# A change to a kernel

A Trainium2 kernel in raw Bass. Each change is traced through the code before it is run; then its result is given, and at the end why.

## The inputs

From the reference program:

~~~python
kernel_name = 'mk_xattn_ffn_d1_seqx_r4_7cc1a6'
~~~

The reference program's inputs, by name, type and shape:

~~~text
x: float32 [4, 1024, 256]
ctx_1024: float32 [4, 77, 256]
L0_xattn_w_q: float32 [256, 256]
L0_xattn_b_q: float32 [256]
L0_xattn_w_kv: float32 [512, 256]
L0_xattn_b_kv: float32 [512]
L0_xattn_w_out: float32 [256, 256]
L0_xattn_b_out: float32 [256]
L0_ffn_wg: float32 [256, 8]
L0_ffn_fc1_w: float32 [8, 1024, 256]
L0_ffn_fc1_b: float32 [8, 1024]
L0_ffn_fc2_w: float32 [8, 1024, 256]
L0_ffn_fc2_b: float32 [8, 256]
L0_ffn_ln_gamma: float32 [256]
L0_ffn_ln_beta: float32 [256]
~~~

## The kernel

This version passes the check below. Parts that the changes do not touch are left out, as marked.

~~~python
import concourse.bass as bass
from concourse import mybir
from contextlib import ExitStack
def xattn_moe_kernel(nc, x, ctxT, wqT, bq, wkT, bk, wvT, bv, woT, bo, wg, w1T, b1T, w2, b2, gamma, beta, out):
    f32, f32r, bf16, i32 = mybir.dt.float32, mybir.dt.float32r, mybir.dt.bfloat16, mybir.dt.int32
    ALU, ACT, AX = mybir.AluOpType, mybir.ActivationFunctionType, mybir.AxisListType.X
    ds = bass.ds
    P = 128
    N, D = x.shape
    NT = N // P
    DC = D // P
    _, NB, NK = ctxT.shape
    TPB = NT // NB
    NH, DH = 16, 16
    HH = NH // 2
    KC = HH // 2 * NK
    KH = HH * NK
    NJ = 5
    JW = 124
    JS = JW - 1
    VW = P + HH
    assert JS * (NJ - 1) + JW == KH
    NE, _, HID = w1T.shape
# ... lines 24 to 32 left out
    PAIRS = NT // 2
# ... lines 34 to 40 left out
    def wait(engine, sem, value):
        if not isinstance(value, int) or value > 0:
            engine.wait_ge(sem, value)
    def in_register(engine, value):
        return value if isinstance(value, int) else engine.snap(value)
    def within(t, n):
        return not isinstance(t, int) or 0 <= t < n
# ... lines 48 to 51 left out
    with root:
        def sb(name, shape, dt=f32, where=root):
            return where.enter_context(nc.sbuf_tensor(name, shape, dt))
        X = sb("X", [P, NT, D])
# ... lines 56 to 70 left out
        A = only_attn
        KH_hi = sb("KH_hi", [P, NB * 2 * KH], f32r, A)
        KH_lo = sb("KH_lo", [P, NB * 2 * KH], f32r, A)
        VB = sb("VB", [JW, NB * 2 * NJ * VW], f32, A)
        probs = sb("probs", [P, 2, 2 * KH], f32, A)
        probsT = sb("probsT", [JW, 2 * NJ, P], f32, A)
        wq_hi, wq_lo, wo_hi, wo_lo = (sb(n, [P, DC, D], f32r, A) for n in ("wq_hi", "wq_lo", "wo_hi", "wo_lo"))
        wg_sb = sb("wg_sb", [P, DC, P], f32, A)
        bq_sb, bk_sb = sb("bq_sb", [P, DC], f32, A), sb("bk_sb", [P, DC], f32, A)
        bv_sb, bo_sb = sb("bv_sb", [P, D], f32, A), sb("bo_sb", [P, D], f32, A)
        head_of_feature = sb("head_of_feature", [P, HH], f32, A)
        head_of_row = sb("head_of_row", [JW, NJ, HH], f32, A)
# ... lines 83 to 100 left out
        S = ExitStack()
        ctx_sb = sb("ctx_sb", [P, DC, NB * NK], f32, S)
        kT = sb("kT", [P, DC, NB * NK], f32, S)
        kT_hi, kT_lo = sb("kT_hi", [P, DC, NB * NK], f32r, S), sb("kT_lo", [P, DC, NB * NK], f32, S)
        v_sb = sb("v_sb", [NK, NB, D], f32, S)
        key_of_row = sb("key_of_row", [NK, HH, NK], f32, S)
        wq_sb, wk_sb, wv_sb, wo_sb = (sb(n, [P, DC, D], f32, S) for n in ("wq_sb", "wk_sb", "wv_sb", "wo_sb"))
# ... lines 108 to 136 left out
        w2_hi, w2_lo = sb("w2_hi", [P, 2, HJ, D], f32r, M), sb("w2_lo", [P, 2, HJ, D], f32r, M)
        b2_sb = sb("b2_sb", [P, NE, D], f32, M)
        xg = sb("xg", [P, 2, 2, D], f32, M)
# ... lines 140 to 142 left out
        y_sb = sb("y_sb", [P, 2, 2, D], f32, M)
# ... lines 144 to 149 left out
        res = sb("res", [P, NT, D], f32, C)
        z = sb("z", [P, NT, D], f32, C)
# ... lines 152 to 154 left out
        banks = root.enter_context(nc.psum_tensor("banks", [P, 8, 512], f32))
        PT, PV, TR, PJ = 4, 5, 6, 7
        QB, LB = 0, 1
        XT, YB = 4, 5
        for name in (
            "load_small load_wq load_wkv load_wo load_ctx load_wg load_b1 load_b2 load_gb load_w1 load_w2 trash_zeroed gates_stored "
            "cleared half_made ident_made masks_made wg_cleared zero_made v_ones_made k_lo_made route_consts "
            "rstd1_made x_biased rstd2_made xn1_centred xn2_centred xn2_made column_made b1_copied w_lo_made beta_added rstd3_made z_scaled "
            "kT_made xn1T_hi_made q_hi_made pT_made probs_made valsT_hi_made xn2T_made logits_made router_exp row_made "
            "xT_hi_made h_made y_scaled w_hi_made z_made "
            "kT_done v_done v_rows_done xn1T_done q_done scores_done pT_done pv_done valsT_done out_done "
            "xn2T_done logits_done counted placed rows_transposed fc1_done fc2_done "
            "kT_split v_made v_placed k_hi_made wq_split wo_split st1_made mv1_made var1_made xn1_made "
# ... lines 168 to 170 left out
        ).split():
            sems[name] = root.enter_context(nc.semaphore(name))
        def sem(name):
            return sems[name]
        def dma_sem(name):
            return root.enter_context(nc.semaphore(name))
        load_x = [dma_sem(f"load_x{i}") for i in range(4)]
        load_small, load_wq, load_wkv, load_wo = sem("load_small"), sem("load_wq"), sem("load_wkv"), sem("load_wo")
        load_ctx, load_wg, load_b1, load_b2 = sem("load_ctx"), sem("load_wg"), sem("load_b1"), sem("load_b2")
        load_gb, load_w1, load_w2 = sem("load_gb"), sem("load_w1"), sem("load_w2")
        xn_stored = [dma_sem(f"xn_stored{u}") for u in range(2)]
        gathered = [dma_sem(f"gathered{u}") for u in range(2)]
        scattered = [dma_sem(f"scattered{u}") for u in range(2)]
        load_gate = [dma_sem(f"load_gate{u}") for u in range(2)]
# ... lines 185 to 194 stand in the diff
            for i in (PAIRS - 2, PAIRS - 1, PAIRS):
                step(i, 0)
                step(i, 1)
            step(PAIRS + 1, 0)
        def expert_steps(engine, step):
            for c in range(SPE):
                step(0, c)
            with engine.Fori(0, 3) as g:
                for c in range(SPE, 3 * SPE):
                    step(g, c)
            for c in range(7 * SPE, NST + 3):
                step(0, c)
        def combine_steps(engine, step):
            for c in range(RING):
                step(0, c)
            with engine.Fori(1, NG // RING) as j:
                for c in range(RING):
                    step(j, c)
            for c in range(4):
                step(NG // RING, c)
        def batch_of(t):
            if isinstance(t, int):
                return t // TPB
            return nc.s_assert_within(t >> 3, 0, NB - 1,
                                      skip_runtime_bounds_check_because="t is a token tile of the loop, below 32")
        EARLY, LATE = slice(0, NT - 4), slice(NT - 4, NT)
        def within_st(g, c):
            return not isinstance(g, int) or 0 <= 10 * g + c < NST
# ... lines 223 to 228 left out
        def _(sp):
            sp.dma_start(ctx_sb[:], ctxT.rearrange("(c p) b k -> p c (b k)", p=P)).then_inc(load_ctx, 16)
            sp.dma_start(wk_sb[:], wkT.rearrange("(c p) o -> p c o", p=P)).then_inc(load_wkv, 16)
            sp.dma_start(X[:, 0:4, :], x_t[:, 0:4, :]).then_inc(load_x[0], 16)
            sp.dma_start(wv_sb[:], wvT.rearrange("(c p) o -> p c o", p=P)).then_inc(load_wkv, 16)
            sp.dma_start(wq_sb[:], wqT.rearrange("(c p) o -> p c o", p=P)).then_inc(load_wq, 16)
            for n, (a, b) in enumerate(((4, 12), (12, 22), (22, NT))):
                sp.dma_start(X[:, a:b, :], x_t[:, a:b, :]).then_inc(load_x[n + 1], 16)
            sp.dma_start(wo_sb[:], woT.rearrange("(c p) o -> p c o", p=P)).then_inc(load_wo, 16)
# ... lines 238 to 240 left out
            sp.dma_start(sum_rows[N:N + 4 * P, :].rearrange("(q p) d -> p q d", p=P),
                         zero_row[:].unsqueeze(1).to_broadcast([P, 4, D])).then_inc(sem("trash_zeroed"), 16)
            sp.dma_start(gamma_sb[:], row(gamma)).then_inc(load_gb, 16)
            sp.dma_start(beta_sb[:], row(beta)).then_inc(load_gb, 16)
            def store_xn(i, u):
                if within(2 * i + u - 3, NT):
                    sp.wait_ge(sem("xn2_made"), 2 * i + u - 2)
                    for rows in (xn_t, sum_t):
                        sp.dma_start(rows[:, ds(2 * i + u - 3, 1), :].rearrange("p a d -> p (a d)"),
                                     xn2[:, 1 - u, :]).then_inc(xn_stored[1 - u], 16)
            attention_steps(sp, store_xn)
            sp.wait_ge(sem("logits_made"), NT)
            sp.dma_start(b2_sb[:], b2.rearrange("(a e) d -> a e d", a=1).to_broadcast([P, NE, D])).then_inc(load_b2, 16)
# ... lines 254 to 262 left out
            for g in range(NG + 6):
                if within(g, NG):
                    c, t = g % RING, slice(g * GT, (g + 1) * GT)
                    wait(sp, load_res[c], 16 * (g // RING))
# ... lines 267 to 273 left out
        def _(pool):
            g = nc.gpsimd
            g.memset(ident[:], 0.0).then_inc(sem("cleared"), 1)
            g.memset(key_of_row[:], 0.0).then_inc(sem("cleared"), 1)
            g.memset(head_of_feature[:], 1.0).then_inc(sem("cleared"), 1)
            g.memset(head_of_row[:], 1.0).then_inc(sem("cleared"), 1)
            g.memset(minus_half[:], -0.5).then_inc(sem("half_made"), 1)
            pool.wait_ge(sem("cleared"), 4)
            g.affine_select(out=ident[:], in_=ident[:], compare_op=ALU.not_equal, fill=1.0, base=0,
                            pattern=[[-1, P]], channel_multiplier=1).then_inc(sem("ident_made"), 1)
            g.affine_select(out=key_of_row[:], in_=key_of_row[:], compare_op=ALU.not_equal, fill=1.0, base=0,
                            pattern=[[0, HH], [-1, NK]], channel_multiplier=1).then_inc(sem("masks_made"), 1)
            g.affine_select(out=head_of_feature[:], in_=head_of_feature[:], compare_op=ALU.is_ge, fill=0.0, base=0,
                            pattern=[[-DH, HH]], channel_multiplier=1).then_inc(sem("cleared"), 1)
            g.affine_select(out=head_of_row[:], in_=head_of_row[:], compare_op=ALU.is_ge, fill=0.0, base=0,
                            pattern=[[JS, NJ], [-NK, HH]], channel_multiplier=1).then_inc(sem("cleared"), 1)
            pool.wait_ge(sem("cleared"), 6)
            g.affine_select(out=head_of_feature[:], in_=head_of_feature[:], compare_op=ALU.is_ge, fill=0.0,
                            base=DH - 1, pattern=[[DH, HH]], channel_multiplier=-1).then_inc(sem("masks_made"), 1)
            g.affine_select(out=head_of_row[:], in_=head_of_row[:], compare_op=ALU.is_ge, fill=0.0,
                            base=NK - 1, pattern=[[-JS, NJ], [NK, HH]], channel_multiplier=-1).then_inc(sem("cleared"), 1)
            pool.wait_ge(sem("cleared"), 7)
            g.memset(head_of_row[0:1, 1:NJ, :], 0.0).then_inc(sem("masks_made"), 1)
            g.memset(wg_sb[:], 0.0).then_inc(sem("wg_cleared"), 1)
            g.memset(zero_row[:], 0.0).then_inc(sem("zero_made"), 1)
            pool.wait_ge(sem("masks_made"), 3)
            vb = VB[:].rearrange("r (b f j w) -> r (b f) j w", f=2, j=NJ, w=VW)
            for bf in range(2 * NB):
                g.tensor_copy(vb[:, bf, :, P:VW], head_of_row[:]).then_inc(sem("v_ones_made"), 1)
            def rstd_first(j):
# ... lines 304 to 317 stand in the diff
            pool.wait_ge(sem("cleared"), 9)
            g.affine_select(out=upper[:], in_=upper[:], compare_op=ALU.is_ge, fill=-1.0, base=0,
                            pattern=[[1, P]], channel_multiplier=-1).then_inc(sem("route_consts"), 1)
            g.memset(keep_going[:, :, 0:1], 0.0).then_inc(sem("route_consts"), 1)
            g.iota(iota_lo[:], pattern=[[1, P]], base=0, channel_multiplier=0,
# ... lines 323 to 331 left out
            g.iota(first_of[:], pattern=[[-1, NE]], base=NE, channel_multiplier=0,
                   allow_small_or_imprecise_dtypes=True).then_inc(sem("route_consts"), 1)
            def bias(j):
                if within(j, PAIRS):
                    pool.wait_ge(sem("xn1_made"), 2 * j + 2)
# ... lines 337 to 343 stand in the diff
                rows = X[:, ds(tile, 1), :].rearrange("p a d -> p (a d)")
                g.tensor_tensor(out, rows, mean.to_broadcast([P, D]), ALU.subtract).then_inc(sem(name), 1)
            def scale(out, rstd, name):
                g.tensor_tensor(out, out, rstd.to_broadcast([P, D]), ALU.mult).then_inc(sem(name), 1)
            def step(i, u):
                t = 2 * i + u
                if u == 1 and within(i + 2, PAIRS):
                    for w in range(2):
                        if w == 0:
                            pool.wait_ge(sem("xn1T_done"), i + 2)
                            pool.wait_ge(sem("rstd1_made"), i + 3)
                        centre(xn1[:, w, :], t + 3 + w, mv1[:, w, 0:1], "xn1_centred")
                    pool.wait_ge(sem("xn1_centred"), 2 * (i + 1))
                    for w in range(2):
                        scale(xn1[:, w, :], rstd1[:, w:w + 1], "xn1_made")
                if within(t - 2, NT):
                    pool.wait_ge(sem("var2_made"), t - 1)
                    g.tensor_tensor(rstd2[:, u:u + 1], var2[:, u:u + 1], minus_half[:, 0:1], ALU.pow)\
                        .then_inc(sem("rstd2_made"), 1)
                    wait(pool, sem("xn2T_done"), t - 3)
                    wait(pool, xn_stored[u], 32 * (i - 1))
                    centre(xn2[:, u, :], t - 2, mv2[:, u, 0:1], "xn2_centred")
                    pool.wait_ge(sem("rstd2_made"), t - 1)
                    pool.wait_ge(sem("xn2_centred"), t - 1)
                    scale(xn2[:, u, :], rstd2[:, u:u + 1], "xn2_made")
                if u == 0:
                    bias(i + 1)
                    rstd_first(i + 2)
            attention_steps(pool, step)
            def gather(st):
                if within(st, NST):
                    u = st % 2
                    wait(pool, sem("rows_transposed"), st - 1)
# ... lines 377 to 380 left out
            def gather_gates(st):
                if within(st, NST):
                    u, k = st % 2, st % (2 * SPE)
                    wait(pool, load_gate[u], 32 * (st // 2))
                    wait(pool, sem("y_scaled"), st + 1 - 2 * SPE)
# ... lines 386 to 389 left out
            def scatter(st):
                if within(st, NST):
                    u = st % 2
                    wait(pool, scattered[1 - u], 32 * ((st + 1) // 2))
                    pool.wait_ge(sem("y_scaled"), st + 1)
                    for q in range(2):
                        g.indirect_dma_start(sum_rows, bass.IndirectOffsetOnAxis(ap=slot_ids[:, st, 1, q:q + 1], axis=0),
                                             y_sb[:, u, q, :], None, bounds_check=N + 4 * P - 1, oob_is_err=False,
                                             compute_op=ALU.add).then_inc(scattered[u], 16)
            def split_quarter(e, n):
                par = e % 2
                wait(pool, sem("fc2_done"), SPE * (e - 1))
                wait(pool, load_w1 if n < 2 else load_w2, 16 * (e + 1))
# ... lines 403 to 406 left out
                g.tensor_tensor(lo, raw, hi.bitcast(f32), ALU.subtract).then_inc(sem("w_lo_made"), 1)
# ... lines 408 to 411 left out
            for k in range(NC // CH):
                pool.wait_ge(sem("onehot_made"), 2 * k + 1)
                wait(pool, sem("placed"), CH * (k - 1))
                g.tensor_tensor(oh_id[:, k % 2, :, 1, :], oh_hi[:, k % 2],
                                col_no[:, k * CH:(k + 1) * CH].unsqueeze(2).to_broadcast([P, CH, NS]), ALU.mult)\
                    .then_inc(sem("column_made"), 1)
            pool.wait_ge(sem("ids_made"), 1)
            for u in range(2):
                pool.wait_ge(xn_stored[u], 32 * PAIRS)
# ... lines 421 to 427 left out
            for st in range(NST + 2):
# ... lines 429 to 431 left out
                if st < NT:
                    g.tensor_tensor(X[:, st, :], X[:, st, :], beta_sb[:], ALU.add).then_inc(sem("beta_added"), 1)
# ... lines 434 to 436 left out
            def combine(j, c):
# ... lines 438 to 442 left out
                if within(s - 2, NG):
                    for q in range(GT):
                        pool.wait_ge(sem("z_made"), GT * (s - 2) + q + 1)
                        zt = z[:, ds((s - 2) * GT + q, 1), :].rearrange("p a d -> p (a d)")
                        g.tensor_tensor(zt, zt, gamma_sb[:], ALU.mult).then_inc(sem("z_scaled"), 1)
            combine_steps(pool, combine)
        @block.scalar
        def _(act):
            a = nc.scalar
            act.dma_start(bq_sb[:], bq).then_inc(load_small, 16)
            act.dma_start(bk_sb[:], bk).then_inc(load_small, 16)
            act.dma_start(bv_sb[:], row(bv)).then_inc(load_small, 16)
            act.dma_start(bo_sb[:], row(bo)).then_inc(load_small, 16)
            act.dma_start(b1_sb[:], b1T).then_inc(load_b1, 16)
            act.wait_ge(sem("wg_cleared"), 1)
            act.dma_start(wg_sb[:, :, 0:NE], wg.rearrange("(c p) e -> p c e", p=P)).then_inc(load_wg, 16)
            act.wait_ge(load_small, 16 * 4)
            for f in range(DC):
                act.wait_ge(sem("kT_done"), f + 1)
                a.activation(kT[:, f, :], banks[:, f, 0:NB * NK], ACT.Identity, bias=bk_sb[:, f:f + 1])\
                    .then_inc(sem("kT_made"), 1)
# ... lines 464 to 479 left out
            def step(i, u):
                t = 2 * i + u
                if isinstance(i, int) and i == PAIRS + 1:
                    router_exp(0, EARLY)
                def probs_transposed(n):
                    if within(t - 1, NT):
                        f, w = n // 2, (3, 2)[n % 2]
                        j0 = NJ * f + 3 * (n % 2)
                        act.wait_ge(sem("pT_done"), 4 * (t - 1) + n + 1)
                        a.activation(probsT[:, j0:j0 + w, :].rearrange("r j q -> r (j q)"),
                                     banks[0:JW, PT, 0:w * P], ACT.Copy).then_inc(sem("pT_made"), 1)
                def exp(f):
                    if within(t, NT):
                        act.wait_ge(sem("shifted"), 2 * t + f + 1)
                        e = probs[:, u, f * KH:(f + 1) * KH]
                        a.activation(e, e, ACT.Exp, scale=SCALE).then_inc(sem("probs_made"), 1)
                probs_transposed(0)
                if within(t - 2, NT):
                    act.wait_ge(sem("valsT_done"), t - 1)
                    a.activation(valsT_hi[:].rearrange("p c q -> p (c q)"), banks[:, TR, 0:256], ACT.Copy)\
                        .then_inc(sem("valsT_hi_made"), 1)
                probs_transposed(1)
                exp(0)
                if u == 0:
                    first_layernorm(i + 1)
                else:
                    queries(i + 1)
                probs_transposed(2)
                exp(1)
                probs_transposed(3)
                if within(t - 3, NT):
                    act.wait_ge(sem("xn2T_done"), t - 2)
                    a.activation(xn2T[:].rearrange("p c q -> p (c q)"), banks[:, TR, 256:512], ACT.Copy)\
                        .then_inc(sem("xn2T_made"), 1)
                    done = in_register(act, t - 2)
                    act.wait_ge(load_wg, 16)
                    act.wait_ge(sem("logits_done"), done)
                    a.activation(logits[:, ds(t - 3, 1), :].rearrange("p a e -> p (a e)"), banks[:, PJ, 256:256 + NE],
                                 ACT.Copy).then_inc(sem("logits_made"), 1)
            attention_steps(act, step)
            router_exp(1, LATE)
            def rows_of_chunk(k):
                act.wait_ge(sem("onehot_made"), 2 * k + 1)
                wait(act, sem("placed"), CH * (k - 1))
                a.activation(oh_id[:, k % 2, :, 0, :], oh_hi[:, k % 2], ACT.Copy, scale=my_row[:, 0:1])\
                    .then_inc(sem("row_made"), 1)
            def split_quarter(e, par, n):
                wait(act, sem("fc2_done"), SPE * (e - 1))
                wait(act, load_w1 if n < 2 else load_w2, 16 * (e + 1))
# ... lines 529 to 552 left out
            def expert_step(gq, c):
                rows_hi(gq, c + 1)
                if within_st(gq, c):
                    st = 10 * gq + c
                    for j in range(HJ):
                        if j % 2 == 0:
                            wait(act, sem("h_lo_made"), 4 * (st - 1) + j // 2 + 1)
# ... lines 560 to 579 left out
        def _(pe):
            t_ = nc.tensor
            def mm3(o, a_hi, a_lo, b_hi, b_lo, first, last):
                t_.matmul(o, a_hi, b_hi, start=first, stop=False)
                t_.matmul(o, a_hi, b_lo, start=False, stop=False)
                return t_.matmul(o, a_lo, b_hi, start=False, stop=last)
            pe.wait_ge(load_ctx, 16)
            pe.wait_ge(load_wkv, 32)
            for f in range(DC):
                for c in range(DC):
                    m = t_.matmul(banks[:, f, 0:NB * NK], wk_sb[:, c, f * P:(f + 1) * P], ctx_sb[:, c, :],
                                  start=(c == 0), stop=(c == DC - 1))
                m.then_inc(sem("kT_done"), 1)
            for b in range(NB):
                for c in range(DC):
# ... lines 595 to 611 stand in the diff
                    for v in range(2):
                        for c in range(DC):
                            m = t_.transpose(banks[:, LB, c * 256 + v * P:c * 256 + (v + 1) * P],
                                             xn1[:, v, c * P:(c + 1) * P], ident[:])
                    m.then_inc(sem("xn1T_done"), 1)
            def queries(j):
                if within(j, PAIRS):
                    pe.wait_ge(sem("xn1T_hi_made"), j + 1)
                    pe.wait_ge(sem("xn1T_lo_made"), j + 1)
                    for f in range(DC):
                        for c in range(DC):
                            fs = slice(f * P, (f + 1) * P)
# ... lines 624 to 639 stand in the diff
                        pe.wait_ge(sem("q_hi_made"), DC * (i + 1))
                        pe.wait_ge(sem("q_lo_made"), DC * (i + 1))
                        wait(pe, sem("shifted"), 2 * (t - 1) + f + 1)
                        if f == 0 and u == 1 and within(i + 1, PAIRS):
                            pe.wait_ge(sem("xn1T_hi_made"), i + 2)
                            pe.wait_ge(sem("xn1T_lo_made"), i + 2)
# ... lines 646 to 650 left out
                def transpose_probs(n):
                    if within(t - 1, NT):
# ... lines 653 to 655 left out
                        wait(pe, sem("pT_made"), 4 * (t - 1) + n)
                        for j in range(j0, j0 + w):
                            m = t_.transpose(banks[0:JW, PT, (j - j0) * P:(j - j0 + 1) * P],
                                             probs[:, 1 - u, f * KH + j * JS:f * KH + j * JS + JW], ident[:])
                        m.then_inc(sem("pT_done"), 1)
                def weigh_values(n):
                    if within(t - 1, NT):
# ... lines 663 to 665 left out
                        if n == 0:
                            wait(pe, sem("vals_made"), t - 1)
                        pe.wait_ge(sem("pT_made"), 4 * (t - 1) + n + 1)
                        for j in range(j0, j0 + w):
                            m = t_.matmul(banks[:, PV, f * VW:(f + 1) * VW], probsT[:, NJ * f + j, :],
                                          VB[:, ds(((2 * b + f) * NJ + j) * VW, VW)],
                                          start=(j == 0), stop=(j == NJ - 1))
# ... lines 673 to 676 left out
                if within(t - 2, NT):
                    pe.wait_ge(sem("vals_made"), t - 1)
                    wait(pe, sem("xn2T_made"), t - 3)
                    for c in range(DC):
                        m = t_.transpose(banks[:, TR, c * P:(c + 1) * P], vals[:, c * P:(c + 1) * P], ident[:])
# ... lines 682 to 685 left out
                if within(i + 1, PAIRS):
# ... lines 687 to 692 left out
                if within(t - 2, NT):
                    pe.wait_ge(sem("valsT_hi_made"), t - 1)
                    pe.wait_ge(sem("valsT_lo_made"), t - 1)
                    wait(pe, sem("logits_made"), t - 3)
                    for c in range(DC):
                        m = mm3(banks[:, PJ, 0:D], valsT_hi[:, c, :], valsT_lo[:, c, :], wo_hi[:, c, :], wo_lo[:, c, :],
# ... lines 699 to 702 left out
                if within(t - 3, NT):
# ... lines 704 to 707 left out
                    for c in range(DC):
                        m = t_.transpose(banks[:, TR, 256 + c * P:256 + (c + 1) * P],
# ... lines 710 to 712 left out
                if within(t - 3, NT):
                    pe.wait_ge(sem("xn2T_made"), t - 2)
                    if within(t - 2, NT):
                        pe.wait_ge(sem("x2_made"), t - 1)
                    for c in range(DC):
                        m = t_.matmul(banks[:, PJ, 256:256 + P], xn2T[:, c, :], wg_sb[:, c, :],
# ... lines 719 to 725 stand in the diff
            t_.matmul(banks[:, 0, :], ones_bf[:], flat, start=True, stop=True).then_inc(sem("counted"), 1)
            t_.matmul(banks[:, 1, :], upper[:], flat, start=True, stop=True).then_inc(sem("counted"), 1)
            for n in range(NC):
                k, w, c = n // CH, n // CH % 2, n % CH
                if c == 0:
                    pe.wait_ge(sem("onehot_made"), 2 * (k + 1))
                    pe.wait_ge(sem("row_made"), k + 1)
                    pe.wait_ge(sem("column_made"), k + 1)
                t_.matmul(banks[:, 2, 0:2 * NS], oh_lo[:, w, c, :], oh_id[:, w, c].rearrange("p a s -> p (a s)"),
                          start=(n == 0), stop=(n == NC - 1)).then_inc(sem("placed"), 1)
            def transpose_rows(gq, c):
                if within_st(gq, c):
# ... lines 738 to 740 left out
                    wait(pe, sem("xT_hi_made"), st)
                    wait(pe, sem("xT_lo_made"), st)
                    for q in range(2):
                        for k in range(DC):
                            m = t_.transpose(banks[:, XT, k * 256 + q * P:k * 256 + (q + 1) * P],
                                             xg[:, u, q, k * P:(k + 1) * P], ident[:])
                    m.then_inc(sem("rows_transposed"), 1)
            def fc1(gq, c):
                if within_st(gq, c):
# ... lines 750 to 755 left out
                    for j in range(HJ):
                        if j % 2 == 0:
                            wait(pe, sem("h_made"), HJ * (st - 1) + j + 2)
# ... lines 759 to 764 left out
            def fc2(gq, c):
                if within_st(gq, c):
# ... lines 767 to 770 left out
                    wait(pe, sem("y_made"), st - 1)
                    for q in range(2):
                        qs = slice(q * P, (q + 1) * P)
                        for j in range(HJ):
                            if q == 0 and j % 2 == 0:
                                pe.wait_ge(sem("h_lo_made"), 4 * st + j // 2 + 1)
                            m = mm3(banks[:, YB + u, q * D:(q + 1) * D], h_hi[:, u, j, qs], h_lo[:, u, j, qs],
# ... lines 778 to 783 left out
                fc2(gq, c - 1)
            expert_steps(pe, expert_step)
        @block.vector
        def _(dve):
            v = nc.vector
            def split(hi, lo, raw, name):
# ... lines 790 to 800 stand in the diff
                        v.bn_stats(st1[:, u, :], X[:, ds(2 * j + u, 1), :].rearrange("p a d -> p (a d)"))\
                            .then_inc(sem("st1_made"), 1)
            def aggregate(j):
                if within(j, PAIRS):
                    for u in range(2):
                        v.bn_aggr(mv1[:, u, :], st1[:, u, :]).then_inc(sem("mv1_made"), 1)
                    dve.wait_ge(sem("mv1_made"), 2 * j + 2)
                    wait(dve, sem("rstd1_made"), j)
                    v.tensor_scalar_add(var1[:], mv1[:, :, 1], EPS_LN).then_inc(sem("var1_made"), 1)
            def normalise_first(j):
                if within(j, PAIRS):
                    dve.wait_ge(sem("rstd1_made"), j + 1)
                    wait(dve, sem("xn1T_done"), j)
                    for u in range(2):
                        v.tensor_scalar(xn1[:, u, :], X[:, ds(2 * j + u, 1), :].rearrange("p a d -> p (a d)"),
                                        mv1[:, u, 0:1], rstd1[:, u:u + 1], ALU.subtract, ALU.mult)\
                            .then_inc(sem("xn1_made"), 1)
            def first_lo(j):
                if within(j, PAIRS):
                    dve.wait_ge(sem("xn1T_hi_made"), j + 1)
                    v.tensor_tensor(xn1T_lo[:].rearrange("p c t -> p (c t)"), banks[:, LB, :],
                                    xn1T_hi[:].rearrange("p c t -> p (c t)").bitcast(f32), ALU.subtract)\
                        .then_inc(sem("xn1T_lo_made"), 1)
            def queries_lo(j):
                if within(j, PAIRS):
                    for f in range(DC):
                        dve.wait_ge(sem("q_hi_made"), DC * (j + 1))
# ... lines 828 to 874 stand in the diff
                    dve.wait_ge(sem("pv_done"), t - 1)
                    pv = banks[:, PV, 0:2 * VW].rearrange("p (f w) -> p f w", w=VW)
                    v.reciprocal(rden[:], pv[:, :, P:VW]).then_inc(sem("rden_made"), 1)
                    dve.wait_ge(sem("rden_made"), t - 1)
                    v.tensor_tensor(vals[:].rearrange("p (f h d) -> p f h d", f=2, d=DH),
                                    pv[:, :, 0:P].rearrange("p f (h d) -> p f h d", d=DH),
                                    rden[:].unsqueeze(3).to_broadcast([P, 2, HH, DH]),
                                    ALU.mult).then_inc(sem("vals_made"), 1)
                def shift(f):
                    if within(t, NT):
                        s = banks[:, 2 * f:2 * f + 2, 0:KC].rearrange("p c (h k) -> p c h k", k=NK)
# ... lines 886 to 888 left out
                    if f == 1 and u == 0:
                        row_stats(i + 2)
                    if within(t, NT):
                        dve.wait_ge(sem("max_made"), 2 * t + f + 1)
                        wait(dve, sem("pT_made"), 4 * (t - 2) + 2 * f + 2)
                        v.tensor_tensor(probs[:, u, f * KH:(f + 1) * KH].rearrange("p (c h k) -> p c h k", c=2, k=NK),
                                        s, rowmax[:, f, :].rearrange("p (c h) -> p c h", c=2).unsqueeze(3)
                                        .to_broadcast([P, 2, HH // 2, NK]),
                                        ALU.subtract).then_inc(sem("shifted"), 1)
                shift(0)
                if within(t - 2, NT):
                    dve.wait_ge(sem("valsT_hi_made"), t - 1)
                    v.tensor_tensor(valsT_lo[:].rearrange("p c q -> p (c q)"), banks[:, TR, 0:256],
                                    valsT_hi[:].rearrange("p c q -> p (c q)").bitcast(f32), ALU.subtract)\
# ... lines 903 to 906 left out
                if within(t - 2, NT):
                    dve.wait_ge(sem("out_done"), t - 1)
                    dve.wait_ge(sem("x_biased"), t - 1)
                    if u == 0 and within(i + 2, PAIRS):
                        dve.wait_ge(sem("st1_made"), 2 * i + 6)
                    xt = X[:, ds(t - 2, 1), :].rearrange("p a d -> p (a d)")
                    v.tensor_tensor(xt, banks[:, PJ, 0:D], xt, ALU.add).then_inc(sem("x2_made"), 1)
                elif u == 0 and within(i + 2, PAIRS):
                    dve.wait_ge(sem("st1_made"), 2 * i + 6)
                if u == 0:
                    aggregate(i + 2)
                    first_lo(i + 1)
                if within(t - 2, NT):
                    dve.wait_ge(load_x[3], 16)
                    dve.wait_ge(sem("x2_made"), t - 1)
                    v.bn_stats(st2[:, u, :], xt).then_inc(sem("st2_made"), 1)
                    dve.wait_ge(load_x[3], 16)
                    dve.wait_ge(sem("st2_made"), t - 1)
# ... lines 925 to 931 stand in the diff
                ins.then_inc(sem("routed"), 1)
                dve.wait_ge(sem("routed"), done[0])
            def top_two(part, tiles):
                n = tiles.stop - tiles.start
                def over_e(x2):
                    return x2.unsqueeze(2).to_broadcast([P, n, NE])
# ... lines 938 to 940 left out
                v.tensor_tensor(sc, lg, over_e(tsum[:, tiles]), ALU.subtract).then_inc(sem("router_shifted"), 1)
                dve.wait_ge(sem("router_exp"), part + 1)
                then(v.tensor_reduce(tsum[:, tiles], sc, AX, ALU.add))
                then(v.reciprocal(trec[:, tiles], tsum[:, tiles]))
                then(v.tensor_tensor(sc2, sc, over_e(trec[:, tiles]), ALU.mult))
                for r in range(NR):
                    then(v.tensor_reduce(tmax[:, r, tiles], sc2, AX, ALU.max))
                    then(v.tensor_tensor(wh, sc2, over_e(tmax[:, r, tiles]), ALU.is_equal))
                    then(v.tensor_tensor(wh, wh, first_of[:].unsqueeze(1).to_broadcast([P, n, NE]), ALU.mult))
# ... lines 950 to 952 left out
                    if r == 0:
                        dve.wait_ge(sem("sel_made"), NR * part + 1)
                        then(v.scalar_tensor_tensor(sc2, sel[:, 0, tiles], -2.0, sc2, ALU.mult, ALU.add))
# ... lines 956 to 961 left out
            then(v.tensor_tensor_scan(scan_e[:].rearrange("p e c -> p (e c)"),
                                      keep_going[:].rearrange("p e c -> p (e c)"),
                                      count_e[:].rearrange("p e c -> p (e c)"), 0.0, ALU.mult, ALU.add))
            flat_place = place[:].rearrange("p r t e -> p (r t) e")
            then(v.tensor_tensor(flat_place, banks[:, 1, :].rearrange("p (c e) -> p c e", e=NE),
                                 scan_e[:].rearrange("p e c -> p c e"), ALU.add))
            then(v.tensor_tensor(flat_place, flat_place, sel[:].rearrange("p r t e -> p (r t) e"), ALU.mult))
            then(v.tensor_reduce(loc[:], flat_place, AX, ALU.add))
            then(v.tensor_scalar(kept[:], loc[:], float(CAP), None, ALU.is_le))
            pick = tpick[:].rearrange("p r t -> p (r t)")
            then(v.scalar_tensor_tensor(pos[:], pick, -float(CAP), loc[:], ALU.mult, ALU.add))
            then(v.tensor_scalar_add(pos[:], pos[:], float(NE * CAP - 1)))
            then(v.tensor_scalar(slot_lo[:], pos[:], -(P - 1) / 2.0, 1.0 / P, ALU.add, ALU.mult))
            then(v.tensor_copy(hi_i[:], slot_lo[:]))
            then(v.tensor_copy(slot_hi[:], hi_i[:]))
            then(v.scalar_tensor_tensor(slot_lo[:], slot_hi[:], -float(P), pos[:], ALU.mult, ALU.add))
            then(v.tensor_scalar_add(slot_hi[:], slot_hi[:], 1.0))
            then(v.tensor_tensor(slot_hi[:], slot_hi[:], kept[:], ALU.mult))
            then(v.tensor_scalar_add(slot_hi[:], slot_hi[:], -1.0))
            for k in range(NC // CH):
                w, cols = k % 2, slice(k * CH, (k + 1) * CH)
                wait(dve, sem("placed"), CH * (k - 1))
                v.tensor_tensor(oh_hi[:, w], iota_hi[:].unsqueeze(1).to_broadcast([P, CH, NS]),
                                slot_hi[:, cols].unsqueeze(2).to_broadcast([P, CH, NS]), ALU.is_equal)\
                    .then_inc(sem("onehot_made"), 1)
                v.tensor_tensor(oh_lo[:, w], iota_lo[:].unsqueeze(1).to_broadcast([P, CH, P]),
                                slot_lo[:, cols].unsqueeze(2).to_broadcast([P, CH, P]), ALU.is_equal)\
                    .then_inc(sem("onehot_made"), 1)
            then(v.tensor_tensor(tsum[:], tmax[:, 0, :], tmax[:, 1, :], ALU.add))
            then(v.tensor_scalar_max(tsum[:], tsum[:], EPS_GATE))
            then(v.reciprocal(trec[:], tsum[:]))
            then(v.tensor_tensor(gates[:], tmax[:], trec[:].unsqueeze(1).to_broadcast([P, NR, NT]), ALU.mult))
            gflat = gates[:].rearrange("p r t -> p (r t)")
            v.tensor_tensor(gflat, gflat, kept[:], ALU.mult).then_inc(sem("gates_made"), 1)
# ... lines 996 to 999 left out
            then(v.scalar_tensor_tensor(sid[:], empty[:], float(P), tab[:, 0:NS], ALU.mult, ALU.add))
            then(v.tensor_scalar(above[:], sid[:], float(N + P), -float(N), ALU.is_ge, ALU.mult))
            then(v.tensor_tensor(sid[:], sid[:], above[:], ALU.add))
            v.tensor_scalar(slot_ids[:, :, 0, :], sid[:].rearrange(pair, q=2), -float(P), 0.0, ALU.add, ALU.max)\
                .then_inc(sem("ids_made"), 1)
            then(v.scalar_tensor_tensor(above[:], empty[:], 0.0, trash[:].rearrange("p s q -> p (s q)"),
                                        ALU.is_equal, ALU.mult))
            v.scalar_tensor_tensor(slot_ids[:, :, 1, :], sid[:].rearrange(pair, q=2), -float(P),
                                   above[:].rearrange(pair, q=2), ALU.add, ALU.add).then_inc(sem("ids_made"), 1)
            dve.wait_ge(sem("ids_made"), 2)
            then(v.scalar_tensor_tensor(sid[:], tab[:, 0:NS], float(NC), empty[:], ALU.mult, ALU.add))
            v.tensor_scalar(slot_ids[:, :, 2, :], sid[:].rearrange(pair, q=2), -1.0, 0.0, ALU.add, ALU.max)\
# ... lines 1012 to 1021 left out
            def expert_step(gq, c):
                if within_st(gq, c - 2):
# ... lines 1024 to 1026 left out
                    wait(dve, scattered[u], 32 * (5 * gq + (c - 2) // 2))
                    v.tensor_tensor(y_sb[:, u], banks[:, YB + u, :].rearrange("p (q d) -> p q d", d=D),
                                    b2_sb[:, ds(e, 1), :].to_broadcast([P, 2, D]), ALU.add).then_inc(sem("y_made"), 1)
                rows_lo(gq, c + 1)
                if within_st(gq, c):
                    st, u = 10 * gq + c, c % 2
                    for n in range(HJ // 2):
# ... lines 1034 to 1036 left out
                        if n == 0:
                            wait(dve, sem("fc2_done"), st - 1)
                        v.tensor_copy(hi, raw).then_inc(sem("h_hi_made"), 1)
                        dve.wait_ge(sem("h_hi_made"), 4 * st + n + 1)
                        v.tensor_tensor(lo, raw, hi.bitcast(f32), ALU.subtract).then_inc(sem("h_lo_made"), 1)
            expert_steps(dve, expert_step)
            dve.wait_ge(sem("beta_added"), NT)
            def combine(j, c):
# ... lines 1045 to 1050 left out
                if within(s - 1, NG):
                    r = (c - 1) % RING
                    dve.wait_ge(sem("rstd3_made"), s)
                    v.scalar_tensor_tensor(nmr_d[:, r, :], mv_d[:, r, :, 0], -1.0, rstd_d[:, r, :],
                                           ALU.mult, ALU.mult).then_inc(sem("nmr_made"), 1)
                if within(s, NG):
                    dve.wait_ge(sem("st3_made"), GT * (s + 1))
                if within(s - 4, NG):
                    t = ds((s - 4) * GT, GT)
                    dve.wait_ge(sem("z_scaled"), GT * (s - 3))
                    v.tensor_tensor(z[:, t, :], z[:, t, :], X[:, t, :], ALU.add).then_inc(sem("out_made"), 1)
# ... lines 1062 to 1109 left out
~~~

## The check

Each version is built for the chip and then run in the instruction-level simulator with its race detector on. The run must end, and the outputs must be finite and agree with the reference within bounds. A version can fail by a data race, a semaphore race, a deadlock, NaN or inf, wrong values, a read of memory that it has not written, or a refusal by the build. The simulator fills memory that was never written with NaN and refuses most reads of bytes that still belong to an earlier tile.

## Change 1, to the kernel above

~~~diff
--- before.py
+++ after.py
@@ -185,10 +185,12 @@
         load_res = [dma_sem(f"load_res{u}") for u in range(RING)]
         stored = dma_sem("stored")
         block = root.enter_context(nc.Block())
-        def attention_steps(engine, step):
+        def attention_steps(engine, step, spread=None):
             for i in (0, 1, 2):
-                step(i, 0)
-                step(i, 1)
+                for u in (0, 1):
+                    step(i, u)
+                    if spread is not None and 2 * i + u < NB - 1:
+                        spread(2 * i + u + 1)
             with engine.Fori(3, PAIRS - 2) as i:
                 step(i, 0)
                 step(i, 1)
@@ -304,14 +306,18 @@
                 if within(j, PAIRS):
                     pool.wait_ge(sem("var1_made"), j + 1)
                     g.tensor_tensor(rstd1[:], var1[:], minus_half[:, 0:2], ALU.pow).then_inc(sem("rstd1_made"), 1)
-            rstd_first(0)
-            pool.wait_ge(sem("kT_split"), 2 * DC)
-            for f in range(DC):
-                for b in range(NB):
+            def spread_lo(b):
+                for f in range(DC):
                     g.tensor_tensor(KH_lo[:, (b * 2 + f) * KH:(b * 2 + f + 1) * KH].rearrange("p (h k) -> p h k", k=NK),
                                     kT_lo[:, f, b * NK:(b + 1) * NK].unsqueeze(1).to_broadcast([P, HH, NK]),
                                     head_of_feature[:].unsqueeze(2).to_broadcast([P, HH, NK]),
                                     ALU.mult).then_inc(sem("k_lo_made"), 1)
+            rstd_first(0)
+            pool.wait_ge(sem("kT_split"), 2 * DC)
+            spread_lo(0)
+            rstd_first(1)
+            for b in range(1, NB):
+                spread_lo(b)
             g.memset(ones_bf[:], 1.0).then_inc(sem("route_consts"), 1)
             g.memset(upper[:], 0.0).then_inc(sem("cleared"), 1)
             g.memset(keep_going[:], 1.0).then_inc(sem("cleared"), 1)
@@ -337,7 +343,6 @@
                     for v in range(2):
                         xt = X[:, ds(2 * j + v, 1), :].rearrange("p a d -> p (a d)")
                         g.tensor_tensor(xt, xt, bo_sb[:], ALU.add).then_inc(sem("x_biased"), 1)
-            rstd_first(1)
             pool.wait_ge(load_small, 16 * 4)
             bias(0)
             def centre(out, tile, mean, name):
@@ -595,17 +600,15 @@
                     m = t_.matmul(banks[0:NK, 2 + b // 2, (b % 2) * D:(b % 2 + 1) * D],
                                   ctx_sb[:, c, b * NK:(b + 1) * NK], wv_sb[:, c, :], start=(c == 0), stop=(c == DC - 1))
                 m.then_inc(sem("v_done"), 1)
-            pe.wait_ge(sem("masks_made"), 3)
-            rows = key_of_row[:].rearrange("k h r -> k (h r)")
-            for n in range(NB * NJ):
-                b, j = divmod(n, NJ)
-                if j == 0:
-                    pe.wait_ge(sem("v_made"), b + 1)
-                wait(pe, sem("v_placed"), n - 3)
-                t_.matmul(banks[0:JW, 4 + n % 4, 0:D], rows[:, j * JS:j * JS + JW], v_sb[:, b, :],
-                          start=True, stop=True).then_inc(sem("v_rows_done"), 1)
-            pe.wait_ge(sem("v_placed"), NB * NJ)
-            pe.wait_ge(sem("ident_made"), 1)
+            def spread(b, banks_of):
+                pe.wait_ge(sem("masks_made"), 3)
+                pe.wait_ge(sem("v_made"), b + 1)
+                rows = key_of_row[:].rearrange("k h r -> k (h r)")
+                for j in range(NJ):
+                    n = b * NJ + j
+                    wait(pe, sem("v_placed"), n + 1 - len(banks_of))
+                    t_.matmul(banks[0:JW, banks_of[n % len(banks_of)], 0:D], rows[:, j * JS:j * JS + JW], v_sb[:, b, :],
+                              start=True, stop=True).then_inc(sem("v_rows_done"), 1)
             def first_layernorm(j):
                 if within(j, PAIRS):
                     pe.wait_ge(sem("xn1_made"), 2 * j + 2)
@@ -624,16 +627,28 @@
                             m = mm3(banks[:, QB, f * 256:(f + 1) * 256], wq_hi[:, c, fs], wq_lo[:, c, fs],
                                     xn1T_hi[:, c, :], xn1T_lo[:, c, :], c == 0, c == DC - 1)
                     m.then_inc(sem("q_done"), 1)
+            pe.wait_ge(sem("ident_made"), 1)
+            pe.wait_ge(sem("kT_made"), DC)
             first_layernorm(0)
             pe.wait_ge(sem("wq_split"), 2)
             queries(0)
-            pe.wait_ge(sem("k_hi_made"), 2 * NB)
-            pe.wait_ge(sem("k_lo_made"), 2 * NB)
-            pe.wait_ge(sem("wo_split"), 2)
-            pe.wait_ge(load_wg, 16)
-            pe.wait_ge(sem("v_ones_made"), 2 * NB)
+            spread(0, (4, 5))
+            pe.wait_ge(sem("v_made"), NB)
+            pe.wait_ge(sem("k_hi_made"), 2)
+            pe.wait_ge(sem("k_lo_made"), 2)
             def step(i, u):
                 t = 2 * i + u
+                if isinstance(i, int) and t == 1:
+                    pe.wait_ge(sem("v_placed"), NJ)
+                    pe.wait_ge(sem("v_ones_made"), 2 * NB)
+                if isinstance(i, int) and t == 2:
+                    pe.wait_ge(sem("wo_split"), 2)
+                    pe.wait_ge(sem("v_placed"), NB * NJ)
+                if isinstance(i, int) and t == 3:
+                    pe.wait_ge(load_wg, 16)
+                if isinstance(i, int) and t == 5:
+                    pe.wait_ge(sem("k_hi_made"), 2 * NB)
+                    pe.wait_ge(sem("k_lo_made"), 2 * NB)
                 def scores(f):
                     if within(t, NT):
                         b = batch_of(t)
@@ -719,7 +734,11 @@
                                       start=(c == 0), stop=(c == DC - 1))
                     m.then_inc(sem("logits_done"), 1)
                 weigh_values(3)
-            attention_steps(pe, step)
+            def spread_rest(b):
+                if b == 1:
+                    for n in range(1, NB):
+                        spread(n, (TR, PJ))
+            attention_steps(pe, step, spread_rest)
             pe.wait_ge(sem("route_consts"), 9)
             pe.wait_ge(sem("sel_made"), 2 * NR)
             flat = sel[:].rearrange("p r t e -> p (r t e)")
@@ -790,11 +809,6 @@
                 v.tensor_copy(hi[:], raw[:]).then_inc(sem(name), 1)
                 dve.wait_ge(sem(name), 1)
                 v.tensor_tensor(lo[:], raw[:], hi[:].bitcast(f32), ALU.subtract).then_inc(sem(name), 1)
-            def stats_first(j):
-                if within(j, PAIRS):
-                    row_stats(j)
-                    dve.wait_ge(sem("st1_made"), 2 * j + 2)
-                    aggregate(j)
             def row_stats(j):
                 if within(j, PAIRS):
                     for u in range(2):
@@ -828,47 +842,53 @@
                         v.scalar_tensor_tensor(q_lo[:, f, :], banks[:, QB, f * 256:(f + 1) * 256], bq_sb[:, f:f + 1],
                                                q_hi[:, f, :].bitcast(f32), ALU.add, ALU.subtract)\
                             .then_inc(sem("q_lo_made"), 1)
-            dve.wait_ge(load_small, 64)
-            for f in range(DC):
-                dve.wait_ge(sem("kT_made"), f + 1)
-                v.tensor_copy(kT_hi[:, f, :], kT[:, f, :]).then_inc(sem("kT_split"), 1)
-            for f in range(DC):
-                dve.wait_ge(sem("kT_split"), DC)
-                v.tensor_tensor(kT_lo[:, f, :], kT[:, f, :], kT_hi[:, f, :].bitcast(f32), ALU.subtract)\
-                    .then_inc(sem("kT_split"), 1)
-            for b in range(NB):
-                dve.wait_ge(sem("v_done"), 2 * (b // 2) + 2)
-                v.tensor_tensor(v_sb[:, b, :], banks[0:NK, 2 + b // 2, (b % 2) * D:(b % 2 + 1) * D], bv_sb[0:NK, :],
-                                ALU.add).then_inc(sem("v_made"), 1)
-            dve.wait_ge(load_x[0], 16)
-            stats_first(0)
-            normalise_first(0)
-            stats_first(1)
-            dve.wait_ge(load_wq, 16)
-            split(wq_hi, wq_lo, wq_sb, "wq_split")
-            dve.wait_ge(sem("masks_made"), 3)
-            for n in range(NB * NJ):
-                b, j = divmod(n, NJ)
-                dve.wait_ge(sem("v_rows_done"), n + 1)
-                v.tensor_tensor(VB[:].rearrange("r (b f j w) -> r b f j w", b=NB, f=2, j=NJ)[:, b, :, j, 0:P]
-                                .rearrange("r f (h d) -> r f h d", d=DH),
-                                banks[0:JW, 4 + n % 4, 0:D].rearrange("r (f h d) -> r f h d", f=2, d=DH),
-                                head_of_row[:, j, :].unsqueeze(1).unsqueeze(3).to_broadcast([JW, 2, HH, DH]),
-                                ALU.mult).then_inc(sem("v_placed"), 1)
-            first_lo(0)
-            for f in range(DC):
-                for b in range(NB):
+            def spread_values(b):
+                dve.wait_ge(sem("masks_made"), 3)
+                for j in range(NJ):
+                    n = b * NJ + j
+                    dve.wait_ge(sem("v_rows_done"), n + 1)
+                    v.tensor_tensor(VB[:].rearrange("r (b f j w) -> r b f j w", b=NB, f=2, j=NJ)[:, b, :, j, 0:P]
+                                    .rearrange("r f (h d) -> r f h d", d=DH),
+                                    banks[0:JW, (4, 5)[n % 2] if b == 0 else (TR, PJ)[n % 2], 0:D]
+                                    .rearrange("r (f h d) -> r f h d", f=2, d=DH),
+                                    head_of_row[:, j, :].unsqueeze(1).unsqueeze(3).to_broadcast([JW, 2, HH, DH]),
+                                    ALU.mult).then_inc(sem("v_placed"), 1)
+            def spread_keys(b):
+                for f in range(DC):
                     v.tensor_tensor(KH_hi[:, (b * 2 + f) * KH:(b * 2 + f + 1) * KH].rearrange("p (h k) -> p h k", k=NK),
                                     kT_hi[:, f, b * NK:(b + 1) * NK].bitcast(f32).unsqueeze(1)
                                     .to_broadcast([P, HH, NK]),
                                     head_of_feature[:].unsqueeze(2).to_broadcast([P, HH, NK]),
                                     ALU.mult).then_inc(sem("k_hi_made"), 1)
+            for f in range(DC):
+                dve.wait_ge(sem("kT_made"), f + 1)
+                v.tensor_copy(kT_hi[:, f, :], kT[:, f, :]).then_inc(sem("kT_split"), 1)
+            dve.wait_ge(load_x[0], 16)
+            row_stats(0)
+            dve.wait_ge(sem("st1_made"), 2)
+            aggregate(0)
+            for f in range(DC):
+                dve.wait_ge(sem("kT_split"), DC)
+                v.tensor_tensor(kT_lo[:, f, :], kT[:, f, :], kT_hi[:, f, :].bitcast(f32), ALU.subtract)\
+                    .then_inc(sem("kT_split"), 1)
+            normalise_first(0)
+            dve.wait_ge(load_wq, 16)
+            split(wq_hi, wq_lo, wq_sb, "wq_split")
+            dve.wait_ge(sem("masks_made"), 3)
+            spread_keys(0)
+            first_lo(0)
+            dve.wait_ge(load_small, 64)
+            for b in range(NB):
+                dve.wait_ge(sem("v_done"), 2 * (b // 2) + 2)
+                v.tensor_tensor(v_sb[:, b, :], banks[0:NK, 2 + b // 2, (b % 2) * D:(b % 2 + 1) * D], bv_sb[0:NK, :],
+                                ALU.add).then_inc(sem("v_made"), 1)
             queries_lo(0)
+            spread_values(0)
+            row_stats(1)
+            dve.wait_ge(sem("st1_made"), 4)
+            aggregate(1)
             normalise_first(1)
-            dve.wait_ge(load_wo, 16)
-            split(wo_hi, wo_lo, wo_sb, "wo_split")
-            for n in range(1, 4):
-                dve.wait_ge(load_x[n], 16)
+            dve.wait_ge(load_x[1], 16)
             def step(i, u):
                 t = 2 * i + u
                 if within(t - 2, NT):
@@ -925,7 +945,16 @@
                     v.bn_aggr(mv2[:, u, :], st2[:, u, :]).then_inc(sem("mv2_made"), 1)
                     dve.wait_ge(sem("mv2_made"), t - 1)
                     v.tensor_scalar_add(var2[:, u:u + 1], mv2[:, u, 1:2], EPS_LN).then_inc(sem("var2_made"), 1)
-            attention_steps(dve, step)
+            def spread_rest(b):
+                if b == 1:
+                    for n in range(1, NB):
+                        spread_values(n)
+                    dve.wait_ge(load_wo, 16)
+                    split(wo_hi, wo_lo, wo_sb, "wo_split")
+                    for n in (2, 3):
+                        dve.wait_ge(load_x[n], 16)
+                spread_keys(b)
+            attention_steps(dve, step, spread_rest)
             done = [0]
             def then(ins):
                 done[0] += 1
~~~

### Trace

1. Hunks in order.
 - `attention_steps` gains `spread`: for i in (0,1,2) it calls `spread(2i+u+1)` while `2i+u < NB-1`.
 - Pool: KH_lo, formerly one loop, becomes `spread_lo(b)`. `rstd_first(1)` moves between batch 0 and batches 1 to NB-1, and its old place is emptied.
 - PE prologue: the V-spreading loop over banks 4..7 becomes `spread(b, banks_of)`.
 - PE prologue, second part: `kT_made` wait added, `first_layernorm(0)` and `queries(0)` first, then `spread(0,(4,5))`. Other waits move into steps t=1,2,3,5. The other batches use banks (6,7) after step 0.
 - DVE: `stats_first` removed, prologue reordered, `spread_values` and `spread_keys` split by batch, wo split and late load_x waits moved after step 0.

2. Constants. `t >> 3` with t below 32 gives TPB=8, NT=32, NB=4, PAIRS=16. KH = 4*123+124 = 616, so NK=77. D=256 from `banks[:, TR, 0:256]` with DC chunks of P, so DC=2. Spread calls are b=1 after t=0, b=2 after t=1 and b=3 after t=2; 2i+u=3 gives none.

3. Does bank 0 or 1 get overwritten while ACT still reads kT? kT sits in banks 0 and 1; `first_layernorm(0)` writes LB=1 and `queries(0)` writes QB=0. The old order implied the read was over through v_placed. The new `pe.wait_ge(sem("kT_made"), DC)` waits for 2, one increment per ACT read of the bank. This is the line that closes it.

4. V results are in banks 2 and 3. DVE reads them into v_sb (v_made reaches 4). Scores with f=1 use banks 2 and 3, as `banks[:, 2 * f:2 * f + 2, ...]` shows. PE waits `v_made`, NB before step 0, so neither stale overwrite nor a two-engine bank collision, which the Trainium skill's PSUM page describes as an error, can occur.

5. Spread of batch 0: n=0..4, PE bank (4,5)[n%2], DVE reads `(4, 5)[n % 2] if b == 0`. The wait is `v_placed >= n-1`: n=2 waits 1 (bank 4 read by n=0), n=4 waits 3 (bank 4 read by n=2). DVE waits `v_rows_done >= n+1`. Both sides match.

6. Batches 1..3: n=5..19, banks (6,7)[n%2] on both sides. n=5 uses bank 7 and waits 4; n=6 uses bank 6 and waits 5; n=7 uses bank 7 and waits 6 (n=5 read); n=12 waits 11; n=19 waits 18. Total v_placed is 20.

7. Reuse of 4 and 5 as PT and PV: first at t=1 (`within(t - 1, NT)`). PE waits v_placed 5 at t==1, and v_ones_made 8. Reuse of 6 and 7 as TR and PJ: first at t=2, where PE waits v_placed 20. ACT and DVE reads of TR and PJ at t=2 follow PE's own results. Closed.

8. Could the PE spread after step 0 deadlock with DVE? n=5 and n=6 need v_placed 4 and 5, given by `spread_values(0)`. n=7 needs 6, from DVE after its step 0. DVE step 0 needs scores of t=0, and `first_lo(1)` needs xn1T_hi_made 2. ACT produces that from PE's `first_layernorm(1)`, taken to sit in PE step 0 (lines 687 to 692 are left out; ACT's printed step calls it at u==0). That needs xn1_made 4, from `normalise_first(1)` before DVE's steps. No need points to PE step 1.

9. Prologue cycle through `rstd_first(1)` on Pool: it waits var1_made 2.
 - DVE reaches `aggregate(1)` after `first_lo(0)`, v_made, `queries_lo(0)` and `spread_values(0)`. Those need PE's layernorm, queries and spread(0), plus ACT's hi copies.
 - From Pool they need ident, three masks and rstd1_made 1, all issued before `rstd_first(1)`. `aggregate(1)` itself waits rstd1_made 1, also earlier. wg_cleared, which ACT awaits, is earlier too.
 - PE waits k_lo_made 2, given by `spread_lo(0)` before `rstd_first(1)`. `queries(0)` needs xn1T_lo_made 1, and `first_lo(0)` precedes the v_sb work. `spread(0)` needs v_made 1, which DVE makes before `queries_lo(0)`. The chain is acyclic; ACT's lines 464 to 479 are left out.

10. Same-engine reads on DVE: the Trainium skill's VectorE page warns that an immediate read after write needs a semaphore.
 - `row_stats(0)`, then wait st1_made 2, then bn_aggr; inside, mv1_made 2 before var1. For j=1 the waits are 4 and 4.
 - `row_stats(2)` at t=0 brings st1_made to 6, matching `2 * i + 6`. It overwrites st1 after mv1_made 4 was waited.
 - kT_lo reads kT_hi after `kT_split >= DC`. `normalise_first(0)` waits rstd1_made 1, which follows var1 and so mv1. `spread_keys(0)` has the masks wait and the earlier kT_split wait. All have their wait.

11. rstd1 overwritten by `rstd_first(1)` while `normalise_first(0)` reads it? Before var1_made 2 DVE waits v_rows_done 5. PE issues those after `first_layernorm(0)`, which waits xn1_made 2. The read is finished first.

12. KH readiness. Scores for t=0..7 use batch 0: k_hi_made 2 and k_lo_made 2, each from two increments of batch 0. DVE increments k_hi in batch order, Pool k_lo likewise, so the counts name the right batch. Batch 1 starts at t=8. PE waits 8 and 8 at t==5, before the Fori at t=6; DVE's last `spread_keys(3)` follows its step 2. Batches occupy disjoint runs of 1232 columns, so writes to batch 1 beside reads of batch 0 do not overlap. VB runs per batch are 2*5*136 = 1360 columns, also disjoint.

13. Moved loads. bq_sb and bv_sb are read after `load_small, 64`. `load_x[0]` covers tiles 0..3, for pairs 0 and 1. Step 0's `row_stats(2)` reads tiles 4 and 5, covered by load_x[1]. load_x[2] (from tile 12) is waited after step 0; pair 6 is read at i=4. Pool's reads of later tiles follow var1 from DVE and Pool's own rstd1. wo is consumed at t=2 after wo_split 2; wg_sb at t=3 after load_wg.

14. Longer life of S buffers: v_sb, key_of_row, wo_sb and kT_hi are now read into steps 0 to 2. Lines 108 to 136, which show what may share their space, are left out. The printed later loads such as b2_sb follow `logits_made, NT`. No printed write lands there.

15. Names and build: `stats_first` has no printed caller left. `spread_rest` is defined before its use on both engines. `spread_values` reads one PSUM operand and one SBUF operand, with unchanged shapes and partitions from 0.

16. Forecast: no printed line fails. The riskiest new access is PE writing banks 6 and 7 after step 0 and reusing them at t=2; `pe.wait_ge(sem("v_placed"), NB * NJ)` closes it. The remaining doubt is the unseen allocation and ACT prologue. The version should pass.

Verdict before the run: it passes the check (chance of passing: 85 in 100).

### Result

The version passed the check.

## Why change 1 passed

A near version failed with a data race:

~~~text
RaceCondition: Single-core race (core 0)
READ(X) without proper synchronization with prior op WRITE(X) that updates load_x1 to 16, but this READ only waited on load_x1 >= 0. The prior op is SDMA packets on HWDGE queue of SP (qSPDynamicHW) engines 0,1,2,3,4,5,6,7,8,9,10,11,12,13,14,15 (#5 on engine 0).
Prior Instruction I-57 :  SP DMACopy out=[dt.float32@X_set+1024:[[8192, 128], [256, 8], [1, 256]]] in=[dt.float32@in_x_set+131072:[[256, 128], [32768, 8], [1, 256]]] queue=qSPDynamicHW mode=Copy oob_is_err=True cce_op=AluOpType.bypass single_packet=False ant_dge_precooked=True  update:S[load_x1]+=16
[cut]
~~~

From that version to this one:

~~~diff
--- before.py
+++ after.py
@@ -889,4 +889,5 @@
             aggregate(1)
             normalise_first(1)
+            dve.wait_ge(load_x[1], 16)
             def step(i, u):
                 t = 2 * i + u
@@ -951,5 +952,5 @@
                     dve.wait_ge(load_wo, 16)
                     split(wo_hi, wo_lo, wo_sb, "wo_split")
-                    for n in range(1, 4):
+                    for n in (2, 3):
                         dve.wait_ge(load_x[n], 16)
                 spread_keys(b)
~~~

The delicate place is the vector engine's first step. `attention_steps` starts with `step(0, 0)`, and there `row_stats(i + 2)` runs `bn_stats` on tiles 4 and 5 of `X`. Those tiles arrive in the DMA of tiles 4 to 11, which increments `load_x[1]`.

Before the change, the vector prologue waited for loads 1 to 3 before any step. Now the waits for loads 2 and 3 stand in `spread_rest(1)`, which runs only after `step(0, 0)`. The added `dve.wait_ge(load_x[1], 16)` before `step` keeps tiles 4 and 5 safe.

The near version left load 1 in `for n in range(1, 4)` inside `spread_rest`. Its message names the write at `X_set+1024` (element 1024 = 4 × 256, tile 4, 8 tiles long) and a read that "only waited on load_x1 >= 0". The reader is cut off, so the `bn_stats` in `row_stats(2)` is the likely one.

Load 2 begins at tile 12, first read by `row_stats(6)` at i = 4, long after its wait. The deciding rule is that a read of loaded bytes needs synchronization with the DMA's completion first. The message applies it, and the Trainium skill's DMA page says only the full 16 means all data landed. The simulator pass settles nothing about the chip; a chip run is not run.

The trace in hindsight. The forecast was right. Step 13 decided the place that the near version breaks: `row_stats(2)` reads tiles 4 and 5, "covered by load_x[1]", and tile 12 is first read for pair 6 at i = 4. It did not quote `dve.wait_ge(load_x[1], 16)` or say that it stands before `step(0, 0)`, and step 16 called banks 6 and 7 the riskiest access instead.

Steps 8 and 9 rested on left-out lines (the tensor engine's call in `step`, the scalar prologue), and step 14 on the unseen allocation. The pass settles those doubts for the checker: no deadlock and no reported race or clobber of the longer-lived buffers.

To carry over. When load waits move from a prologue into a hook called after the first step, list which tiles that first step already reads ahead, here `row_stats(i + 2)`, and keep the wait for their load before it.
